# A change to a kernel

A Trainium2 kernel in Tile for eight cores. Each change is traced through the code before it is run; then its result is given, and at the end why.

## The inputs

From the reference program:

~~~python
kernel_name = 'mk_early_fusion_d1_tok_img512_r4_6033d2'
~~~

The reference program's inputs, by name, type and shape, before any split over the cores:

~~~text
x: bfloat16 [64, 3, 224, 224]
txt: bfloat16 [64, 128, 128]
L0_tok_W: bfloat16 [128, 2352]
L0_tok_b: bfloat16 [128]
L0_tok_class_token: bfloat16 [1, 128]
L0_tok_pos_embed: bfloat16 [65, 128]
L0_attn_W_qkv: bfloat16 [128, 256]
L0_attn_gn_qkv_scale: bfloat16 [256]
L0_attn_gn_qkv_bias: bfloat16 [256]
L0_attn_rel_emb: bfloat16 [32, 511]
L0_attn_gn_out_scale: bfloat16 [128]
L0_attn_gn_out_bias: bfloat16 [128]
L0_ffn_Wg: bfloat16 [128, 8]
L0_ffn_W1: bfloat16 [8, 128, 512]
L0_ffn_b1: bfloat16 [8, 512]
L0_ffn_W2: bfloat16 [8, 512, 128]
L0_ffn_b2: bfloat16 [8, 128]
~~~

## The kernel

This version passes the check below.

~~~python
from contextlib import nullcontext
import numpy as np
import ml_dtypes
from concourse import mybir, bass
AF = mybir.ActivationFunctionType
ALU = mybir.AluOpType
AX = mybir.AxisListType
F32 = mybir.dt.float32
I32 = mybir.dt.int32
BF = mybir.dt.bfloat16
L = 193
NT = 25
LI = 200
TK = 97
def input_shard_spec():
    A = ("core_a", "core_b", "hbm")
    return {"x": (A, None, None, None), "txt": (A, None, None)}
def _consts():
    p = np.arange(128)[:, None]
    n = np.arange(128)[None, :]
    ident = (p == n).astype(np.float32)
    cmat = ident - 1.0 / 128
    onesm = np.full((128, 128), 1.0 / 128, np.float32)
    maskq = (np.arange(16)[None, :] == p // 8).astype(np.float32)
    maskz = (((p % 32) // 16) == (np.arange(32)[None, :] % 2)).astype(np.float32)
    fold = np.zeros((128, 4, 2, 32), np.float32)
    r = np.arange(128)
    for hh in range(2):
        fold[r, r // 32, hh, hh * 16 + r % 16] = 1.0
    msub = ident.copy()
    msub[0, :] = -1.0
    msub[:, 0] = 0.0
    cb = np.concatenate([ident, cmat, onesm, maskq, maskz, fold.reshape(128, 256), msub], axis=1)
    g8 = (p // 8 == n // 8) / 8.0
    g4 = (p // 4 == n // 4) / 4.0
    h = (n % 64) // 8
    d = n % 8
    selq = (p == h * 16 + 8 + d).astype(np.float32)
    selk = (p == h * 16 + d).astype(np.float32)
    selb = [(p // 8 == b * 8 + n // 16).astype(np.float32) for b in range(2)]
    masks = (np.arange(8)[None, :] == p % 8).astype(np.float32)
    cf = np.concatenate([g8, g4, selq, selk], axis=1).astype(np.float32)
    cb = np.concatenate([cb] + selb + [masks], axis=1)
    return cb.astype(ml_dtypes.bfloat16), cf
def kernel(tc, ins, outs):
    nc = tc.nc
    out = outs[0]
    V, S, G, T = nc.vector, nc.scalar, nc.gpsimd, nc.tensor
    cb_np, cf_np = _consts()
    cb_d = nc.inline_tensor(cb_np, name="cbf16")
    cf_d = nc.inline_tensor(cf_np, name="cf32")
    with tc.sbuf_pool(name="cst", bufs=1) as cst, \
         tc.sbuf_pool(name="wk", bufs=1) as wk, \
         tc.tile_pool(name="dr", bufs=1, space=bass.MemoryType.DRAM) as dr, \
         tc.psum_pool(name="pa", bufs=3) as pa:
        def atile(shape, dt=F32):
            return pa.tile(shape, dt, name="a", tag="a")
        pq_cm = tc.psum_pool(name="pq", bufs=2)
        pt_cm = tc.psum_pool(name="pt", bufs=3)
        pq, ptp = pq_cm.__enter__(), pt_cm.__enter__()
        mainp = {}
        def ptile(shape, dt=F32):
            return pq.tile(shape, dt, name="q", tag="q")
        def ttile(shape, dt=F32):
            return ptp.tile(shape, dt, name="t", tag="t")
        def htile(shape, dt=F32):
            return mainp["h"].tile(shape, dt, name="h", tag="h")
        ET_ = mybir.EngineType
        man = tc.manual_schedule(engines={ET_.Activation, ET_.SP})
        man.__enter__()
        man_pe = tc.manual_schedule(engines={ET_.PE})
        man_pe.__enter__()
        su = wk
        t0_cm = tc.sbuf_pool(name="t0", bufs=1)
        t0 = t0_cm.__enter__()
        Wn = t0.tile([128, 2352], BF, name="Wn")
        xt = [t0.tile([84, 2, 8, 224], BF, name="xt", tag="xt", bufs=2) for p in range(2)]
        txt = su.tile([128, 8, 128], BF, name="txt")
        cb = cst.tile([128, cb_np.shape[1]], BF, name="cb")
        cf = cst.tile([128, 512], F32, name="cf")
        wn = cst.tile([128, 8, 32], BF, name="wn")
        pos = cst.tile([65, 128], BF, name="pos")
        pr = cst.tile([16, 128], BF, name="pr")
        RX = cst.tile([128, 217], BF, name="RX")
        RVa = t0.tile([128, 16, LI], BF, name="RVa")
        RVb = t0.tile([65, 16, LI], BF, name="RVb")
        RV0 = cst.tile([128, 4, NT, 32], BF, name="RV0")
        RV1 = cst.tile([65, 4, NT, 32], BF, name="RV1")
        W1 = t0.tile([128, 8, 512], BF, name="W1")
        W2 = cst.tile([128, 32, 128], BF, name="W2")
        W1r_ = wk.tile([128, NT, L], BF, name="E", tag="E", bufs=3)
        W1r = W1r_[:].rearrange("p a j -> p (a j)")[:, 0:4096].rearrange("p (e f) -> p e f", e=8)
        wg = cst.tile([128, 8], BF, name="wg")
        rel = ins["L0_attn_rel_emb"]
        nc.sync.dma_start(out=Wn[:], in_=ins["L0_tok_W"][:, :])
        def load_x(p, engs):
            if p >= 2:
                xt.append(t0.tile([84, 2, 8, 224], BF, name="xt", tag="xt", bufs=2))
            for b in range(2):
                for c in range(3):
                    engs[b].dma_start(out=xt[p][28 * c:28 * c + 28, b],
                                      in_=ins["x"][2 * p + b, c].rearrange("(y i) w -> i y w", i=28))
        S.dma_start(out=cb[:], in_=cb_d[:, :])
        load_x(0, (nc.sync, S))
        S.dma_start(out=pos[:], in_=ins["L0_tok_pos_embed"][:, :])
        S.dma_start(out=txt[:], in_=ins["txt"][:].rearrange("b t c -> t b c"))
        nc.sync.dma_start(out=wn[:], in_=ins["L0_attn_W_qkv"][:].rearrange("c (h t) -> c h t", h=8))
        nc.sync.dma_start(out=cf[:], in_=cf_d[:, :])
        G.dma_start(out=pr[0:1, :], in_=ins["L0_tok_class_token"][:, :])
        G.dma_start(out=pr[1:2, :], in_=ins["L0_tok_b"][:].unsqueeze(0))
        for r, nm in ((2, "L0_attn_gn_qkv_scale"), (4, "L0_attn_gn_qkv_bias")):
            v = ins[nm][:].rearrange("(o h t) -> o h t", o=1, h=8)
            dst = pr[r:r + 1, :].rearrange("o (h t) -> o h t", h=8)
            G.dma_start(out=dst[:, :, 0:8], in_=v[:, :, 8:16])
            G.dma_start(out=dst[:, :, 8:16], in_=v[:, :, 0:8])
            G.dma_start(out=pr[r + 1:r + 2, :].rearrange("o (h t) -> o h t", h=8), in_=v[:, :, 16:32])
        G.dma_start(out=pr[6:7, :], in_=ins["L0_attn_gn_out_scale"][:].unsqueeze(0))
        G.dma_start(out=pr[7:8, :], in_=ins["L0_attn_gn_out_bias"][:].unsqueeze(0))
        G.dma_start(out=pr[8:16, :], in_=ins["L0_ffn_b2"][:, :])
        G.dma_start(out=wg[:], in_=ins["L0_ffn_Wg"][:, :])
        for s in range(8):
            nc.sync.dma_start(out=RX[16 * s:16 * s + 16, :],
                        in_=bass.AP(tensor=rel, offset=25 * s, ap=[[511, 16], [1, 217]]))
        load_x(1, (nc.sync, nc.sync))
        def loads_rv():
            nc.sync.dma_start(out=RVa[:], in_=bass.AP(tensor=rel, offset=16 * 511, ap=[[1, 128], [511, 16], [1, LI]]))
            nc.sync.dma_start(out=RVb[:], in_=bass.AP(tensor=rel, offset=16 * 511 + 128, ap=[[1, 65], [511, 16], [1, LI]]))
        def loads_w1():
            nc.sync.dma_start(out=W1[:], in_=ins["L0_ffn_W1"][:].rearrange("e d f -> d e f"))
        def loads_w1r():
            nc.sync.dma_start(out=W1r, in_=bass.AP(tensor=ins["L0_ffn_W1"], offset=0, ap=[[0, 128], [128 * 512, 8], [1, 512]]))
        def loads_w2():
            nc.sync.dma_start(out=W2[:], in_=ins["L0_ffn_W2"][:].rearrange("e (k f) d -> f (e k) d", f=128))
        o = 0
        ident = cb[:, o:o + 128]; o += 128
        cmat = cb[:, o:o + 128]; o += 128
        onesm = cb[:, o:o + 128]; o += 128
        maskq = cb[:, o:o + 16]; o += 16
        maskz = cb[:, o:o + 32]; o += 32
        fold = cb[:, o:o + 256].rearrange("p (q k m) -> p q k m", q=4, k=2); o += 256
        msub = cb[:, o:o + 128]; o += 128
        g8, g4, selq, selk = (cf[:, 128 * k:128 * k + 128] for k in range(4))
        selb = [cb[:, o:o + 128], cb[:, o + 128:o + 256]]
        masks = cb[:, o + 256:o + 264]
        nhalf = cst.tile([128, 4], F32, name="nhalf")
        G.memset(nhalf[:], -0.5)
        ebase = cst.tile([128, 4], F32, name="ebase")
        G.memset(ebase[:], float(np.e))
        onec = cst.tile([128, 1], BF, name="onec")
        G.memset(onec[:], 1.0)
        S.preload_act_table_set("natural_log_exp_and_others")
        eps5 = cst.tile([128, 1], F32, name="eps5")
        eps4 = cst.tile([128, 1], F32, name="eps4")
        G.memset(eps5[:], 1e-5)
        G.memset(eps4[:], 1e-4)
        hT = [cst.tile([128, 2, 194], BF, name=f"hT{p}") for p in range(4)]
        XL = [cst.tile([128, 2, L], BF, name=f"XL{p}") for p in range(4)]
        LREL = [cst.tile([128, 16, LI], BF, name=f"LREL{k}") for k in range(2)]
        LQK = [cst.tile([128, 16, LI], BF, name=f"LQK{p}") for p in range(2)]
        maskqf = cst.tile([128, 16, L], BF, name="maskqf")
        QQ = [cst.tile([128, L], BF, name=f"QQ{p}") for p in range(4)]
        KR = [cst.tile([128, L], BF, name=f"KR{p}") for p in range(4)]
        VP0 = [cst.tile([128, 2, 8, 32], BF, name=f"VP0{p}") for p in range(4)]
        VP1 = [cst.tile([65, 2, 8, 32], BF, name=f"VP1{p}") for p in range(4)]
        for k in range(2):
            V.memset(LREL[k][:].rearrange("p a b -> p (a b)").bitcast(F32), 0.0)
        for p in range(4):
            G.memset(VP0[p][:], 0.0)
            G.memset(VP1[p][:], 0.0)
        for p in range(4):
            G.memset(hT[p][:, :, L:194], 0.0)
        for k in range(2):
            G.memset(LQK[k][:, :, L:LI], 0.0)
        wA = cst.tile([128, 8, 16], BF, name="wA")
        wV = cst.tile([128, 8, 16], BF, name="wV")
        wQ = cst.tile([128, 8, 8], BF, name="wQ")
        wK = cst.tile([128, 8, 8], BF, name="wK")
        G.tensor_copy(wA[:, :, 0:8], wn[:, :, 8:16])
        G.tensor_copy(wA[:, :, 8:16], wn[:, :, 0:8])
        G.tensor_copy(wV[:], wn[:, :, 16:32])
        G.tensor_copy(wQ[:], wn[:, :, 0:8])
        G.tensor_copy(wK[:], wn[:, :, 8:16])
        scr = [dr.tile([2, 128, L], BF, name=f"scr{p}") for p in range(4)]
        hot0 = cst.tile([128, 512], BF, name="hot0")
        V.memset(hot0[:], 0.0)
        def warm(n):
            w = ttile([128, 512])
            for _ in range(n):
                T.matmul(w[:], lhsT=hot0[:, 0:128], rhs=hot0[:], start=True, stop=True)
        warm(10)
        WT = su.tile([84, 28, 128], BF, name="WT")
        Wv = Wn[:].rearrange("h (q j) -> h q j", j=28)
        for k in range(4):
            wp = ttile([128, 1024], BF)
            for j in range(7):
                T.transpose(wp[0:84, 128 * j:128 * j + 128], Wv[:, :, 7 * k + j], ident)
            eng = V.tensor_copy if k % 2 == 0 else S.copy
            eng(WT[:, 7 * k:7 * k + 7, :], wp[0:84, 0:896].rearrange("p (j h) -> p j h", j=7))
        PT = cst.tile([128, 16], F32, name="PT")
        posT = cst.tile([128, 65], F32, name="posT")
        ps = atile([128, 1024], BF)
        T.transpose(ps[:, 0:16], pr[:], ident[0:16, 0:16])
        T.transpose(ps[:, 16:81], pos[:], ident[0:65, 0:65])
        V.tensor_copy(PT[:], ps[:, 0:16])
        V.tensor_copy(posT[:], ps[:, 16:81])
        gos, gob = PT[:, 6:7], PT[:, 7:8]
        b2c = cst.tile([128, 1], F32, name="b2c")
        V.tensor_reduce(out=b2c[:], in_=PT[:, 8:16], axis=AX.X, op=ALU.add)
        V.tensor_scalar(out=b2c[:], in0=b2c[:], scalar1=2.0, scalar2=None, op0=ALU.mult)
        def rsqrt(v, np_, n):
            G.tensor_tensor(out=v, in0=v, in1=nhalf[0:np_, 0:n], op=ALU.pow)
        def prep_a(p):
            h = hT[p]
            tile_ = ttile if p < 2 else ptile
            tp = tile_([128, 1024], BF)
            for b in range(2):
                T.transpose(tp[:, 128 * b:128 * b + 128], txt[:, 2 * p + b, :], ident)
            S.copy(h[:, :, 65:L], tp[:, 0:256].rearrange("p (b t) -> p b t", b=2))
            pt = tile_([128, 2, 64])
            xv = xt[p][:].rearrange("q b y (w j) -> q (b y) w j", j=28)
            for j in range(28):
                T.matmul(pt[:].rearrange("h b (y w) -> h (b y) w", w=8), lhsT=WT[:, j, :], rhs=xv[:, :, :, j],
                         start=(j == 0), stop=(j == 27))
                if p and j % (14 if p == 1 else 7) == (13 if p == 1 else 6):
                    yield
            V.scalar_tensor_tensor(out=h[:, :, 1:65], in0=pt[:], scalar=PT[:, 1:2],
                                   in1=posT[:, 1:65].unsqueeze(1).to_broadcast([128, 2, 64]),
                                   op0=ALU.add, op1=ALU.mult)
            V.tensor_tensor(out=h[:, :, 0:1], in0=PT[:, 0:1].unsqueeze(1).to_broadcast([128, 2, 1]),
                            in1=posT[:, 0:1].unsqueeze(1).to_broadcast([128, 2, 1]), op=ALU.mult)
            yield
            hc = tile_([128, 2, L])
            T.matmul(hc[:], lhsT=cmat, rhs=h[:, :, 0:L], start=True, stop=True)
            sq = su.tile([128, 2, L], BF, name="sq", tag="sq", bufs=1)
            S.activation(sq[:], hc[:], AF.Square)
            yield
            va = tile_([128, 2, L])
            T.matmul(va[:], lhsT=onesm, rhs=sq[:], start=True, stop=True)
            rs = su.tile([128, 2, L], F32, name="rs", tag="rs", bufs=1)
            S.activation(rs[:], va[:], AF.Ln, bias=eps5[:])
            S.activation(rs[:], rs[:], AF.Exp, scale=-0.5)
            xl = XL[p]
            V.tensor_tensor(out=xl[:], in0=hc[:], in1=rs[:], op=ALU.mult)
            yield
        def prep_b(p):
            xl = XL[p]
            def proj(w, rev):
                t = ptile([128, 2, L])
                T.matmul(t[:], lhsT=w[:].rearrange("c h e -> c (h e)"), rhs=xl[:, :, ::-1] if rev else xl[:], start=True, stop=True)
                return t
            st = wk.tile([128, 4, 6], F32, name="st", tag="st", bufs=2)
            mv = wk.tile([128, 4, 3], F32, name="mv", tag="mv", bufs=2)
            for c, w in ((0, wA), (1, wV)):
                t = proj(w, c)
                for b in range(2):
                    V.bn_stats(out=st[:, 2 * c + b], in_=t[:, b])
            for k in range(4):
                V.bn_aggr(out=mv[:, k, 0:2], in_=st[:, k])
            V.tensor_tensor(out=mv[:, :, 2], in0=mv[:, :, 0], in1=mv[:, :, 0], op=ALU.mult)
            yield
            if p:
                yield 'gap'
            gp = ptile([128, 64])
            T.matmul(gp[:, 0:12], lhsT=g8, rhs=mv[:].rearrange("p a b -> p (a b)"), start=True, stop=True)
            gs = wk.tile([128, 4, 3], F32, name="gs", tag="gs", bufs=2)
            V.tensor_copy(gs[:].rearrange("p a b -> p (a b)"), gp[:, 0:12])
            vg = wk.tile([128, 4], F32, name="vg", tag="vg", bufs=2)
            m2 = wk.tile([128, 4], F32, name="m2", tag="m2", bufs=2)
            V.tensor_tensor(out=m2[:], in0=gs[:, :, 0], in1=gs[:, :, 0], op=ALU.mult)
            V.tensor_tensor(out=vg[:], in0=gs[:, :, 1], in1=gs[:, :, 2], op=ALU.add)
            V.scalar_tensor_tensor(out=vg[:], in0=vg[:], scalar=1e-4, in1=m2[:], op0=ALU.add, op1=ALU.subtract)
            if True:
                S.activation(vg[:], vg[:], AF.Ln)
                S.activation(vg[:], vg[:], AF.Exp, scale=-0.5)
            else:
                rsqrt(vg[:], 128, 4)
            ac = wk.tile([128, 4, 2], F32, name="ac", tag="ac", bufs=2)
            V.tensor_tensor(out=ac[:, :, 0].rearrange("p (k b) -> p k b", k=2), in0=vg[:].rearrange("p (k b) -> p k b", k=2),
                            in1=PT[:, 2:4].unsqueeze(2).to_broadcast([128, 2, 2]), op=ALU.mult)
            V.tensor_tensor(out=m2[:], in0=gs[:, :, 0], in1=ac[:, :, 0], op=ALU.mult)
            V.tensor_tensor(out=ac[:, :, 1].rearrange("p (k b) -> p k b", k=2),
                            in0=PT[:, 4:6].unsqueeze(2).to_broadcast([128, 2, 2]),
                            in1=m2[:].rearrange("p (k b) -> p k b", k=2), op=ALU.subtract)
            yield
            if p:
                yield 'gap'
                yield 'gap'
            t = proj(wA, 0)
            qn = su.tile([128, 2, L], BF, name="qn", tag="qn", bufs=2)
            for b in range(2):
                V.tensor_scalar(out=qn[:, b], in0=t[:, b], scalar1=ac[:, b, 0:1], scalar2=ac[:, b, 1:2],
                                op0=ALU.mult, op1=ALU.add)
            nc.sync.dma_start(out=scr[p][:].rearrange("b c t -> c b t"), in_=qn[:])
            if p < 2:
                fill_rel(p)
            gq = ptile([128, 64])
            T.matmul(gq[:, 0:4], lhsT=selq, rhs=ac[:, 0:2].rearrange("p a b -> p (a b)"), start=True, stop=True)
            T.matmul(gq[:, 4:8], lhsT=selk, rhs=ac[:, 0:2].rearrange("p a b -> p (a b)"), start=True, stop=True)
            aq = wk.tile([128, 2, 2], F32, name="aq", tag="aq", bufs=2)
            gqv = gq[:, 0:8].rearrange("p (q b c) -> p q b c", q=2, b=2)
            V.tensor_copy(aq[0:64], gqv[0:64, :, 0])
            V.tensor_copy(aq[64:128], gqv[64:128, :, 1])
            yield
            qk = ptile([128, 2, L])
            for c, w in ((0, wQ), (1, wK)):
                for b in range(2):
                    T.matmul(qk[64 * b:64 * b + 64, c], lhsT=w[:].rearrange("c h e -> c (h e)"),
                             rhs=xl[:, b, ::-1] if c else xl[:, b, :], start=True, stop=True)
            if True:
                S.activation(QQ[p][:], qk[:, 0], AF.Identity, bias=aq[:, 0, 1:2], scale=aq[:, 0, 0:1])
            else:
                V.tensor_scalar(out=QQ[p][:], in0=qk[:, 0], scalar1=aq[:, 0, 0:1], scalar2=aq[:, 0, 1:2], op0=ALU.mult, op1=ALU.add)
            V.tensor_scalar(out=KR[p][:], in0=qk[:, 1], scalar1=aq[:, 1, 0:1], scalar2=aq[:, 1, 1:2], op0=ALU.mult, op1=ALU.add)
            if p < 2:
                fill_qk(p)
            yield
            t = proj(wV, 1)
            vn = su.tile([128, 2, L], BF, name="vn", tag="vn", bufs=2)
            for b in range(2):
                if True:
                    S.activation(vn[:, b], t[:, b], AF.Identity, bias=ac[:, 2 + b, 1:2], scale=ac[:, 2 + b, 0:1])
                else:
                    V.tensor_scalar(out=vn[:, b], in0=t[:, b], scalar1=ac[:, 2 + b, 0:1], scalar2=ac[:, 2 + b, 1:2], op0=ALU.mult, op1=ALU.add)
            yield
            if p:
                yield 'gap'
            vp = ptile([128, 4, 128], BF)
            for b in range(2):
                T.transpose(vp[:, b], vn[:, b, 0:128], ident)
                T.transpose(vp[0:65, 2 + b], vn[:, b, 128:L], ident)
            for b in range(2):
                for (dst, src) in ((VP0[p], vp[:, b]), (VP1[p], vp[0:65, 2 + b])):
                    for hh in range(2):
                        V.tensor_copy(dst[:, b].rearrange("p (g k) m -> p g k m", k=2)[:, :, hh, 16 * hh:16 * hh + 16],
                                      src.rearrange("p (g k d) -> p g k d", k=2, d=16)[:, :, hh])
            yield
        def fill_rel(p):
            for s in range(8):
                ni = min(25, L - 25 * s)
                nc.sync.dma_start(out=LREL[p % 2][16 * s:16 * s + 16, :, 25 * s:25 * s + ni],
                                  in_=scr[p][:, :, 25 * s:25 * s + ni].rearrange("b (h e) t -> e (b h) t", e=16))
        def fill_qk(p):
            (V if p < 2 else G).tensor_tensor(out=LQK[p % 2][:, :, 0:L], in0=QQ[p][:].unsqueeze(1).to_broadcast([128, 16, L]),
                                              in1=maskqf[:], op=ALU.mult)
        G.tensor_copy(maskqf[:], maskq.unsqueeze(2).to_broadcast([128, 16, L]))
        def relayout():
            for dst, src in ((RV0, RVa), (RV1, RVb)):
                for q in range(4):
                    for k in range(2):
                        G.tensor_copy(dst[:, q, :, 16 * k:16 * k + 16],
                                      src[:, :, 50 * q + 25 * k:50 * q + 25 * k + 25].rearrange("j d a -> j a d"))
                    yield
        Es, Ts = {}, {}
        def t_alloc(p):
            ET0 = wk.tile([128, NT, 128], BF, name="ET0", tag="ET0")
            ET1 = wk.tile([65, NT, 128], BF, name="ET1", tag="ET1")
            Z = wk.tile([128, NT, 32], BF, name="Z", tag="Z")
            Ts[p] = (ET0, ET1, Z)
        def chain_tile(p):
            return ttile if p == 0 else atile
        def flip(p, q):
            ET0, ET1, Z = Ts[p]
            E = Es[p]
            n = min(4, NT - 4 * q)
            ep = chain_tile(p)([128, 8, 128], BF)
            for k in range(n):
                T.transpose(ep[:, k], E[:, 4 * q + k, 0:128], ident)
                T.transpose(ep[0:65, 4 + k], E[:, 4 * q + k, 128:L], ident)
            V.tensor_copy(ET0[:, 4 * q:4 * q + n], ep[:, 0:n])
            V.tensor_copy(ET1[:, 4 * q:4 * q + n], ep[0:65, 4:4 + n])
        def wve(p, q):
            ET0, ET1, Z = Ts[p]
            n = min(4, NT - 4 * q)
            wp = chain_tile(p)([128, 4, 32])
            for a in range(4 * q, 4 * q + n):
                for rv, et in ((RV0, ET0), (RV1, ET1)):
                    mv_ = et[:, a].rearrange("p (n s) -> p n s", s=8)
                    for g in range(4):
                        T.matmul(wp[32 * g:32 * g + 32, a - 4 * q].rearrange("p (n k) -> p n k", k=2), lhsT=rv[:, g, a],
                                 rhs=mv_[:, :, 2 * g:2 * g + 2], start=(et is ET0), stop=True,
                                 skip_group_check=True, tile_position=(0, 32 * g))
            V.tensor_tensor(out=Z[:, 4 * q:4 * q + n], in0=wp[:, 0:n],
                            in1=maskz.unsqueeze(1).to_broadcast([128, n, 32]), op=ALU.mult)
        def attn_t(p):
            t_alloc(p)
            for q in range(9):
                if q < 7:
                    flip(p, q)
                if q >= 2:
                    wve(p, q - 2)
                yield
        def first(p):
            lrel = LREL[p % 2][:].rearrange("p n i -> p (n i)").rearrange("p (n a) -> p n a", a=NT)
            lqk = LQK[p % 2][:].rearrange("p n i -> p (n i)").rearrange("p (n a) -> p n a", a=NT)
            E = Es[p] = wk.tile([128, NT, L], BF, name="E", tag="E", bufs=3)
            for g in range(13):
                n = min(2, NT - 2 * g)
                ps = atile([128, 2, L])
                for k in range(n):
                    a = 2 * g + k
                    T.matmul(ps[:, k], lhsT=lrel[:, :, a], rhs=RX[:, a:a + L], start=True, stop=False)
                    T.matmul(ps[:, k], lhsT=lqk[:, :, a], rhs=KR[p][:], start=False, stop=True)
                nm = wk.tile([128, 2], F32, name="nm", tag="nm", bufs=4)
                V.tensor_reduce(out=nm[:, 0:n], in_=ps[:, 0:n], axis=AX.X, op=ALU.max, negate=True)
                for k in range(n):
                    S.activation(E[:, 2 * g + k], ps[:, k], AF.Exp, bias=nm[:, k:k + 1])
                yield
        def attn_out(p, h2, wt):
            gaps = (1, 1, 1)
            tile_ = chain_tile(p)
            ET0, ET1, Z = Ts[p]
            RB = wk.tile([128, 2, LI], F32, name="RB", tag="RB")
            sm = tile_([128, 2, 256])
            for a in range(NT):
                T.matmul(sm[:, 0, a:a + 1], lhsT=ET0[:, a], rhs=onec[:], start=True, stop=False)
                T.matmul(sm[:, 0, a:a + 1], lhsT=ET1[:, a], rhs=onec[0:65], start=False, stop=True)
            rr = wk.tile([128, NT], F32, name="rr", tag="rr", bufs=2)
            V.reciprocal(out=rr[:], in_=sm[:, 0, 0:NT])
            rm = wk.tile([128, 8, NT], BF, name="rm", tag="rm", bufs=1)
            G.tensor_tensor(out=rm[:], in0=rr[:].unsqueeze(1).to_broadcast([128, 8, NT]),
                            in1=masks.unsqueeze(2).to_broadcast([128, 8, NT]), op=ALU.mult)
            yield
            rb = tile_([128, 2, 256])
            for b in range(2):
                T.matmul(rb[:, b, 0:LI], lhsT=selb[b], rhs=rm[:].rearrange("p s a -> p (s a)"), start=True, stop=True)
            V.tensor_copy(RB[:], rb[:, :, 0:LI])
            yield 'av'
            st = wk.tile([128, 2, 6], F32, name="st2", tag="st2", bufs=2)
            mv = wk.tile([128, 2, 3], F32, name="mv2", tag="mv2", bufs=2)
            O = wk.tile([128, 2, LI], F32, name="O", tag="O", bufs=1)
            for b in range(2):
                av = tile_([128, 256])
                avv = av[:, 0:LI].rearrange("p (s a) -> p a s", a=NT)
                for kc in range(2):
                    for hh in range(2):
                        for g in range(4):
                            h = 2 * g + hh
                            lhsT, src = (VP0[p][:, b, h], ET0) if kc == 0 else (VP1[p][:, b, h], ET1)
                            T.matmul(avv[32 * g:32 * g + 32], lhsT=lhsT, rhs=src[:, :, 8 * (b * 8 + h):8 * (b * 8 + h) + 8],
                                     start=(kc == 0 and hh == 0), stop=True,
                                     skip_group_check=True, tile_position=(0, 32 * g))
                for hh in range(2):
                    for q in range(4):
                        for g in range(4):
                            bh = b * 8 + 2 * g + hh
                            T.matmul(avv[32 * g:32 * g + 32, :, 2 * q:2 * q + 2], lhsT=fold[:, q, hh],
                                     rhs=Z[:, :, 2 * bh:2 * bh + 2], start=False, stop=True,
                                     skip_group_check=True, tile_position=(0, 32 * g))
                V.tensor_tensor(out=O[:, b], in0=av[:, 0:LI], in1=RB[:, b], op=ALU.mult)
                V.bn_stats(out=st[:, b], in_=O[:, b, 0:L])
                V.bn_aggr(out=mv[:, b, 0:2], in_=st[:, b])
                yield
            V.tensor_tensor(out=mv[:, :, 2], in0=mv[:, :, 0], in1=mv[:, :, 0], op=ALU.mult)
            yield 'gap'
            gp = tile_([128, 64])
            T.matmul(gp[:, 0:6], lhsT=g4, rhs=mv[:].rearrange("p a b -> p (a b)"), start=True, stop=True)
            gs = wk.tile([128, 2, 3], F32, name="gs2", tag="gs2", bufs=2)
            V.tensor_copy(gs[:].rearrange("p a b -> p (a b)"), gp[:, 0:6])
            vg = wk.tile([128, 2], F32, name="vg2", tag="vg2", bufs=2)
            m2 = wk.tile([128, 2], F32, name="m22", tag="m22", bufs=2)
            V.tensor_tensor(out=m2[:], in0=gs[:, :, 0], in1=gs[:, :, 0], op=ALU.mult)
            V.tensor_tensor(out=vg[:], in0=gs[:, :, 1], in1=gs[:, :, 2], op=ALU.add)
            V.scalar_tensor_tensor(out=vg[:], in0=vg[:], scalar=1e-4, in1=m2[:], op0=ALU.add, op1=ALU.subtract)
            rsqrt(vg[:], 128, 2)
            av_ = wk.tile([128, 2], F32, name="ga", tag="ga", bufs=2)
            cv_ = wk.tile([128, 2], F32, name="gc", tag="gc", bufs=2)
            V.tensor_scalar(out=av_[:], in0=vg[:], scalar1=gos, scalar2=None, op0=ALU.mult)
            V.tensor_tensor(out=m2[:], in0=gs[:, :, 0], in1=av_[:], op=ALU.mult)
            V.tensor_scalar(out=cv_[:], in0=m2[:], scalar1=-1.0, scalar2=gob, op0=ALU.mult, op1=ALU.add)
            yield
            tmp = wk.tile([128, 2, L], F32, name="tmp", tag="tmp", bufs=1)
            for b in range(2):
                V.tensor_scalar(out=tmp[:, b], in0=O[:, b, 0:L], scalar1=av_[:, b:b + 1], scalar2=cv_[:, b:b + 1], op0=ALU.mult, op1=ALU.add)
            V.tensor_tensor(out=h2[:, :, 0:L], in0=tmp[:], in1=hT[p][:, :, 0:L], op=ALU.add)
            V.memset(h2[:, :, L:194], 0.0)
            for _ in range(gaps[0]):
                yield 'gap'
            yield 'ln2'
            tp = tile_([128, 4, 128], BF)
            lg = tile_([128, 64])
            for b in range(2):
                for k in range(2):
                    T.transpose(tp[0:TK, 2 * b + k], h2[:, b, k::2], ident)
                    T.matmul(lg[0:TK, 8 * (2 * b + k):8 * (2 * b + k) + 8], lhsT=h2[:, b, k::2], rhs=wgc[:], start=True, stop=True)
            st4 = wk.tile([128, 4, 6], F32, name="st4", tag="st4", bufs=2)
            mv4 = wk.tile([128, 4, 2], F32, name="mv4", tag="mv4", bufs=2)
            t8 = wk.tile([128, 4, 8], F32, name="t8", tag="t8", bufs=2)
            tps = wk.tile([128, 4, 128], BF, name="tps", tag="tps", bufs=1)
            V.tensor_copy(tps[0:TK], tp[0:TK])
            for k in range(4):
                V.bn_stats(out=st4[0:TK, k], in_=tps[0:TK, k])
            for k in range(4):
                V.bn_aggr(out=mv4[0:TK, k], in_=st4[0:TK, k])
            for k in range(4):
                V.max(out=t8[0:TK, k], in_=lg[0:TK, 8 * k:8 * k + 8])
            vv = wk.tile([128, 4], F32, name="vv", tag="vv", bufs=2)
            V.tensor_scalar(out=vv[0:TK], in0=mv4[0:TK, :, 1], scalar1=1e-5, scalar2=None, op0=ALU.add)
            dl = wk.tile([128, 4], F32, name="dl", tag="dl", bufs=2)
            V.tensor_tensor(out=dl[0:TK], in0=t8[0:TK, :, 1], in1=t8[0:TK, :, 0], op=ALU.subtract)
            rsqrt(vv[0:TK], TK, 4)
            G.tensor_tensor(out=dl[0:TK], in0=dl[0:TK], in1=vv[0:TK, 0:4], op=ALU.mult)
            G.tensor_tensor(out=dl[0:TK], in0=ebase[0:TK], in1=dl[0:TK], op=ALU.pow)
            for _ in range(gaps[1]):
                yield 'gap'
            rp = wk.tile([128, 2, 4], F32, name="rp", tag="rp", bufs=2)
            th = wk.tile([128, 4], F32, name="th", tag="th", bufs=2)
            V.tensor_scalar(out=th[0:TK], in0=dl[0:TK], scalar1=1.0, scalar2=None, op0=ALU.add)
            V.reciprocal(out=th[0:TK], in_=th[0:TK])
            V.tensor_tensor(out=rp[0:TK, 0], in0=th[0:TK], in1=vv[0:TK, 0:4], op=ALU.mult)
            V.tensor_tensor(out=rp[0:TK, 1], in0=rp[0:TK, 0], in1=dl[0:TK], op=ALU.mult)
            wi = wk.tile([128, 2, 4, 128], BF, name="wi", tag="wi", bufs=1)
            V.memset(wi[0:TK, :, :, 0:1], 1.0)
            for i in range(2):
                for k in range(4):
                    V.tensor_scalar(out=wi[0:TK, i, k, 1:128], in0=tps[0:TK, k, 1:128], scalar1=mv4[0:TK, k, 0:1],
                                    scalar2=rp[0:TK, i, k:k + 1], op0=ALU.subtract, op1=ALU.mult)
            for _ in range(gaps[2]):
                yield 'gap'
            wtp = tile_([128, 8, TK + 1], BF)
            for i in range(2):
                for k in range(4):
                    T.transpose(wtp[:, 4 * i + k, 0:TK], wi[0:TK, i, k], ident[0:TK, 0:TK])
            V.tensor_copy(wt[:].rearrange("p i (k t) -> p (i k) t", k=4), wtp[:, :, 0:TK])
            yield
        W1p = cst.tile([128, 8, 512], BF, name="W1p")
        wgc = cst.tile([128, 8], BF, name="wgc")
        def prep_ffn():
            for e in range(8):
                G.tensor_tensor(out=W1p[:, e], in0=W1[:, e], in1=W1r[:, e], op=ALU.subtract)
                yield
            G.dma_start(out=W1p[0:1], in_=ins["L0_ffn_b1"][:].unsqueeze(0))
        NC4 = 4 * TK
        def ffn(p, wt, h2, snd):
            acc = mainp["o"].tile([128, NC4], F32, name="acc", tag="o")
            pend = []
            def mm2(after=None):
                ft, src = pend.pop(0)
                with tc.issue_after(after) if after is not None else nullcontext():
                    T.matmul(acc[:], lhsT=W2[:, ft], rhs=src, start=(ft == 0), stop=(ft == 31))
            for ft in range(32):
                hp = htile([128, 2, 512])
                for i in range(2):
                    mm1 = T.matmul(hp[:, i, 0:NC4], lhsT=W1p[:, ft // 4, 128 * (ft % 4):128 * (ft % 4) + 128], rhs=wt[:, i], start=True, stop=True)
                if len(pend) > 2:
                    mm2(mm1.ins)
                hb = ff.tile([128, 2, NC4], BF, name="hb", tag="hb", bufs=5)
                S.activation(hb[:], hp[:, :, 0:NC4], AF.Gelu)
                hs = ff.tile([128, NC4], BF, name="hs", tag="hs", bufs=5)
                (V if ft % (8 if p < 2 else 2) == 1 else G).tensor_tensor(out=hs[:], in0=hb[:, 0], in1=hb[:, 1], op=ALU.add)
                pend.append((ft, hs[:]))
                yield
            while pend:
                mm2()
            oT = ff.tile([128, 2, 2, TK], BF, name="oT", tag="oT", bufs=2)
            V.scalar_tensor_tensor(out=oT[:].rearrange("p b k t -> p (b k) t"), in0=acc[:].rearrange("p (k t) -> p k t", k=4), scalar=b2c[:],
                                   in1=h2p(h2),
                                   op0=ALU.add, op1=ALU.add)
            op = atile([128, 4, 128], BF)
            for k in range(4):
                T.transpose(op[0:TK, k], oT[:, k // 2, k % 2], ident)
            V.tensor_copy(snd[:], op[0:TK].rearrange("p k c -> p (k c)"))
            yield
        hperm = {}
        def h2p(h2):
            return hperm[id(h2)][:]
        def store(p, snd, rcv):
            with tc.collective(replica_groups=[list(range(8))], shared_outs=[rcv[:]], sems=1) as cc:
                (sem,) = cc.sems
                inc = cc.remote_dma_broadcast_einops(rcv[:], snd[:], remote_sem=sem, repeat="R p f -> S p R f")
                cc.wait_inc(sem, inc, acquire=[rcv[:]])
            ov = out[:].rearrange("(r q) t c -> q t r c", q=8)
            for b in range(2):
                src = rcv[:, :, 256 * b:256 * b + 256]
                dst = ov[2 * p + b]
                nc.sync.dma_start(out=dst[0:192].rearrange("(t k) r c -> t r k c", k=2).rearrange("t r k c -> t r (k c)"), in_=src[0:96])
                nc.sync.dma_start(out=dst[192:193], in_=src[96:97, :, 0:128])
        def run(*gens):
            gens = [iter(g) for g in gens]
            while gens:
                for g in list(gens):
                    try:
                        next(g)
                    except StopIteration:
                        gens.remove(g)
        def mix(main, side, ratio):
            acc = 0.0
            side_live = True
            for _ in main:
                acc += ratio
                while acc >= 1.0 and side_live:
                    acc -= 1.0
                    try:
                        next(side)
                    except StopIteration:
                        side_live = False
        h2s = [cst.tile([128, 2, 194], BF, name=f"h2_{p}") for p in range(3)]
        hps = [cst.tile([128, 4, TK], BF, name=f"hp_{p}") for p in range(3)]
        wts = [cst.tile([128, 2, NC4], BF, name=f"wt_{p}") for p in range(3)]
        for k in range(3):
            hperm[id(h2s[k])] = hps[k]
        def rest(p):
            yield from attn_out(p, h2s[p % 3], wts[p % 3])
            h2 = h2s[p % 3]
            for b in range(2):
                G.tensor_copy(hps[p % 3][:, 2 * b:2 * b + 2, :], h2[:, b].rearrange("p (t k) -> p k t", k=2))
            done.add(p)
            yield
        held = []
        def until(g, mark):
            held.append(g)
            for x in g:
                yield x
                if x == mark:
                    return
        def seq(*gens):
            for g in gens:
                yield from g
        def gap(n):
            for _ in range(n):
                yield
        def filler(p):
            fill_rel(p)
            fill_qk(p)
            yield
        def both(*gens):
            live = [iter(g) for g in gens]
            while live:
                for y in list(live):
                    try:
                        yield next(y)
                    except StopIteration:
                        live.remove(y)
        def slow(g, n):
            for x in g:
                for _ in range(n):
                    yield x
        done = set()
        ps = ttile([128, 64])
        T.matmul(ps[:, 0:8], lhsT=cmat, rhs=wg[:], start=True, stop=True)
        V.tensor_copy(wgc[:], ps[:, 0:8])
        run(prep_a(0))
        load_x(2, (nc.sync, nc.sync))
        loads_rv()
        run(prep_b(0), prep_a(1))
        loads_w1()
        run(relayout(), prep_b(1))
        loads_w1r()
        load_x(3, (nc.sync, nc.sync))
        def drain(g):
            for _ in g:
                pass
        prep2 = seq(prep_a(2), prep_b(2))
        pf = prep_ffn()
        mix(first(0), prep2, 1.5)
        drain(prep2)
        drain(pf)
        fill_rel(2)
        fill_qk(2)
        loads_w2()
        prep3 = seq(prep_a(3), prep_b(3))
        chain0 = seq(attn_t(0), rest(0))
        mix(first(1), both(prep3, chain0), 2.2)
        drain(prep3)
        fill_rel(3)
        fill_qk(3)
        mix(seq(first(2), first(3)), chain0, 0.8)
        drain(chain0)
        t0_cm.__exit__(None, None, None)
        man_pe.__exit__(None, None, None)
        pt_cm.__exit__(None, None, None)
        pq_cm.__exit__(None, None, None)
        ph_cm = tc.psum_pool(name="ph", bufs=2)
        mainp["h"] = ph_cm.__enter__()
        po_cm = tc.psum_pool(name="po", bufs=1)
        mainp["o"] = po_cm.__enter__()
        ff_cm = tc.sbuf_pool(name="ff", bufs=1, reuse_waits="tile")
        ff = ff_cm.__enter__()
        def chain():
            for p in range(1, 4):
                yield from attn_t(p)
                yield from rest(p)
        side = chain()
        for p in range(4):
            while p not in done:
                next(side)
            snd = ff.tile([TK, 512], BF, name="snd", tag="snd", bufs=2)
            mix(ffn(p, wts[p % 3], h2s[p % 3], snd), side, (1, 1, 1, 1)[p])
            rcv = ff.tile([TK, 8, 512], BF, name="rcv", tag="rcv", bufs=2)
            store(p, snd, rcv)
        ff_cm.__exit__(None, None, None)
        po_cm.__exit__(None, None, None)
        ph_cm.__exit__(None, None, None)
        man.__exit__(None, None, None)
~~~

## The check

Each version is built for the chip and then run in the instruction-level simulator with its race detector on. The run must end, and the outputs must be finite and agree with the reference within bounds. A version can fail by a data race, a semaphore race, a deadlock, NaN or inf, wrong values, a read of memory that it has not written, or a refusal by the build. The simulator fills memory that was never written with NaN and refuses most reads of bytes that still belong to an earlier tile. Tile gives a tile its slot at its first write; tiles of one tag take their slots in the order in which the code first writes them, while other ready work may be reordered; a deadlock over slots is found when the kernel is built. The race detector takes semaphore waits and drains, with what follows from them, as order. Queue order serves between TensorE's matmuls and transposes, except in the row-tile case below; on another engine it does not order a compute instruction's write after an earlier compute instruction's read, whatever the distance. It also counts as data races, when nothing orders them, two engines on one PSUM bank and 32-partition quadrant, reads included; two matmuls from different row tiles of one tiling mode into one bank and quadrant; and two Pool instructions in which different Q7 cores both read or both write the same 16 partitions, the cores being counted from each operand's start partition. A wait on an engine's compute instruction covers its earlier compute instructions. Most reads of SBUF or PSUM bytes last written under another tensor's name are refused, padding included.

## Change 1, to the kernel above

~~~diff
--- before.py
+++ after.py
@@ -211,7 +211,7 @@
             G.tensor_tensor(out=v, in0=v, in1=nhalf[0:np_, 0:n], op=ALU.pow)
         def prep_a(p):
             h = hT[p]
-            tile_ = ttile if p < 2 else ptile
+            tile_ = ttile
             tp = tile_([128, 1024], BF)
             for b in range(2):
                 T.transpose(tp[:, 128 * b:128 * b + 128], txt[:, 2 * p + b, :], ident)
@@ -258,8 +258,6 @@
                 V.bn_aggr(out=mv[:, k, 0:2], in_=st[:, k])
             V.tensor_tensor(out=mv[:, :, 2], in0=mv[:, :, 0], in1=mv[:, :, 0], op=ALU.mult)
             yield
-            if p:
-                yield 'gap'
             gp = ptile([128, 64])
             T.matmul(gp[:, 0:12], lhsT=g8, rhs=mv[:].rearrange("p a b -> p (a b)"), start=True, stop=True)
             gs = wk.tile([128, 4, 3], F32, name="gs", tag="gs", bufs=2)
@@ -282,9 +280,6 @@
                             in0=PT[:, 4:6].unsqueeze(2).to_broadcast([128, 2, 2]),
                             in1=m2[:].rearrange("p (k b) -> p k b", k=2), op=ALU.subtract)
             yield
-            if p:
-                yield 'gap'
-                yield 'gap'
             t = proj(wA, 0)
             qn = su.tile([128, 2, L], BF, name="qn", tag="qn", bufs=2)
             for b in range(2):
@@ -322,8 +317,6 @@
                 else:
                     V.tensor_scalar(out=vn[:, b], in0=t[:, b], scalar1=ac[:, 2 + b, 0:1], scalar2=ac[:, 2 + b, 1:2], op0=ALU.mult, op1=ALU.add)
             yield
-            if p:
-                yield 'gap'
             vp = ptile([128, 4, 128], BF)
             for b in range(2):
                 T.transpose(vp[:, b], vn[:, b, 0:128], ident)
@@ -641,29 +634,51 @@
         run(prep_a(0))
         load_x(2, (nc.sync, nc.sync))
         loads_rv()
-        run(prep_b(0), prep_a(1))
-        loads_w1()
-        run(relayout(), prep_b(1))
-        loads_w1r()
-        load_x(3, (nc.sync, nc.sync))
+        def heat(n, k):
+            for _ in range(n):
+                w = atile([128, 512])
+                for _ in range(k):
+                    T.matmul(w[:], lhsT=hot0[:, 0:128], rhs=hot0[:], start=True, stop=True)
+                yield
         def drain(g):
             for _ in g:
                 pass
-        prep2 = seq(prep_a(2), prep_b(2))
+        def fill(p):
+            fill_rel(p)
+            fill_qk(p)
+            return
+            yield
+        def call(f):
+            f()
+            return
+            yield
+        run(prep_b(0), prep_a(1), heat(6, 2))
+        loads_w1()
+        run(relayout(), prep_b(1), prep_a(2), heat(7, 2))
+        loads_w1r()
+        load_x(3, (nc.sync, nc.sync))
         pf = prep_ffn()
-        mix(first(0), prep2, 1.5)
+        pa3 = prep_a(3)
+        prep2 = seq(prep_b(2), prep_b(3))
+        chain0 = seq(attn_t(0), slow(rest(0), 2))
+        def main():
+            for k, x in enumerate(seq(first(0), fill(2), call(loads_w2), first(1))):
+                yield
+                if k % 2 == 1:
+                    next(prep2, None)
+                if k < 13 and k % 2 == 0:
+                    next(pa3, None)
+                    next(pf, None)
+                if k == 12:
+                    drain(pa3)
+                    drain(pf)
+                if k > 13:
+                    next(chain0, None)
+        drain(main())
         drain(prep2)
-        drain(pf)
-        fill_rel(2)
-        fill_qk(2)
-        loads_w2()
-        prep3 = seq(prep_a(3), prep_b(3))
-        chain0 = seq(attn_t(0), rest(0))
-        mix(first(1), both(prep3, chain0), 2.2)
-        drain(prep3)
         fill_rel(3)
         fill_qk(3)
-        mix(seq(first(2), first(3)), chain0, 0.8)
+        mix(seq(first(2), first(3)), chain0, 1.0)
         drain(chain0)
         t0_cm.__exit__(None, None, None)
         man_pe.__exit__(None, None, None)
~~~

### Trace

1. The diff, in order.
 - `prep_a`: `tile_ = ttile` for every p. PSUM tag "t" (3 slots) now also serves p = 2, 3 in place of tag "q" (2 slots).
 - `prep_b`: four `yield 'gap'` lines go, so only the interleaving moves.
 - New `heat`: matmuls of `hot0` into tag "a" (3 slots). New `fill` and `call` are lazy generators.
 - `run` calls: `heat(6, 2)` joins the first. `prep_a(2)` and `heat(7, 2)` join the second.
 - New `main()`: steps `first(0)`, `fill(2)`, `loads_w2`, `first(1)`, with `prep2`, `pa3`, `pf` and `chain0` as sides. It touches LREL, LQK, scr, XL and E slots.
 - `chain0` uses `slow(rest(0), 2)`; the last `mix` ratio becomes 1.0.

2. Names and generators. `fill`, `call`, `main` and `pa3` are defined before use, `drain` is moved above its callers, and `slow` and `seq` precede the changed block. `fill` and `call` have a `yield` after `return`, so their bodies run when `seq` reaches them and produce no step. Therefore `enumerate` gives k = 0..12 for the 13 yields of `first(0)`, and k = 13..25 for `first(1)`.

3. Does `prep_b(2)` finish before `fill(2)` reads `scr[2]` and `QQ[2]`? With gaps removed `prep_b` yields after mv, ac, aq, QQ/KR, vn and VP: six. `next(prep2, None)` runs at odd k: 1, 3, 5, 7, 9, 11, which is six calls. At k = 11 the VP copies have been issued. `fill(2)` executes when the generator is advanced past k = 12. The `dma_start(out=scr[p]...)` came at k = 5 and `QQ[p]` at k = 7, so both precede their reads in program order and Tile makes the waits.

4. Does `prep_b(3)` start before `XL[3]` is written? `prep_a` at p = 3 yields at j = 6, 13, 20, 27, then after h, after sq, after xl: seven. `next(pa3, None)` runs at k = 0, 2, ..., 12: seven, and `drain(pa3)` follows at k = 12. `prep_b(3)` is entered by the seventh call on `prep2`, at k = 13. `XL[3]` is written before it is read. For p = 2, `XL[2]` is complete because `run(relayout(), prep_b(1), prep_a(2), heat(7, 2))` returns only when all four end.

5. Does `fill` overwrite LREL or LQK that a `first` still reads? `fill(2)` writes index 0, and `first(0)` has issued all its matmuls by k = 12. `first(1)` uses index 1. `prep_b(3)` skips its own fill because of `if p < 2`. `fill_rel(3)` and `fill_qk(3)` come after `drain(main())`, hence after all of `first(1)`, and after `drain(prep2)`. The DMA waits are on reads issued earlier, so SP in program order cannot block itself there.

6. PE is under manual schedule, so a slot that a PE write waits for must not be one that only a later PE instruction frees. Tag "t": one `prep_a` holds at most hc and va together, two of three slots. `prep_a(1)` runs in the first `run`, `prep_a(2)` in the second, `pa3` ends at k = 12, and `chain0` first runs at k = 14. No two users of "t" overlap. In `attn_out(0)` the maximum is tp and lg, two slots, consumed within one step.

7. Tag "q": now only `prep_b`, one p at a time since `run(prep_b(0), ...)`, `run(..., prep_b(1), ...)` and `seq(prep_b(2), prep_b(3))` are sequential. Each step holds at most two tiles and reads them in that step. Dropping the gaps merely shortens the distance; the reads by VectorE and ScalarE remain tracked accesses. Closed without a cycle.

8. Tag "a": `heat` writes a [128, 512] fp32 tile, 2 KiB, one bank, with two `start=True, stop=True` matmuls that nobody reads. `hot0` was zeroed by `V.memset`. Both writes are TensorE with the full array, in queue order; the Trainium skill's PSUM page says matmuls start and complete in program order. The heats end before `first(0)` takes "a". An unread tile's release depends only on its matmuls.

9. E slots (3): W1r at `loads_w1r`, then E0, E1, E2, E3. E2 takes W1r's slot: readers are the eight subtractions of `prep_ffn`, seven stepped and the last by `drain(pf)` at k = 12, before `first(2)`. E3 takes E0's slot: E0 is read by `flip(0, 0..6)`, on calls one to seven of `chain0`, at k = 14..20. `first(3)` comes later. The live set is then E1, E2, E3, which fits.

10. xt slots (2): `load_x(2)` takes xt[0]'s slot after `run(prep_a(0))`; `load_x(3)` takes xt[1]'s after `prep_a(1)`. `prep_a(2)` in the second `run` reads xt[2], loaded on SP ahead of `loads_rv` and of every `fill_rel`. `pa3` is lazy, and xt[3] is appended before its first step. No read finds a missing tile.

11. SBUF tags with one buffer: sq and rs belong to successive `prep_a`s that do not overlap; ET0, ET1 and Z are taken by p = 0 and next by p = 1 after `drain(chain0)`. Tags qn, vn, st, mv, gs, vg, m2, ac, aq have two buffers and a single running `prep_b`; `attn_out` uses other tags (st2, mv2, gs2).

12. `chain0` inputs: RV0/RV1 come from `relayout` in the second `run`, Es[0] is complete at k = 12, VP0/VP1 at p = 0 from the first `run`, and wgc before it. `slow` repeats yields only; `done.add(0)` is reached before the final yield, and `drain(chain0)` guarantees it, so the later `while p not in done` loop is unchanged. `loads_w2` is called once, ahead of `ffn`.

13. Pool and SP neighbours: `fill_qk(2)` and the subtractions start at partition 0, so each core keeps its own partitions. On SP the order is `fill_rel(2)`, W2, then the qn store for p = 3 at k = 17; none of these is awaited by a PE instruction that precedes it.

14. Weighing. The riskiest new access is `prep_b(3)` reading `XL[3]` with `fill(2)` reading `scr[2]`; the line `if k == 12: drain(pa3)` and six odd steps before it close both with no margin to spare but correctly. Slot liveness stays within bounds for t, q, a, E and xt. No fault stands, so the forecast is a pass.

Verdict before the run: it passes the check (chance of passing: 88 in 100).

### Result

The version passed the check.

## Why change 1 passed

A near version read memory that it had not written, or went out of bounds:

~~~text
concourse.bass_interp.WorkerFailure: Worker process crashed during simulation: 1 (exit code 1), 2 (exit code 1), 3 (exit code 1), 4 (exit code 1), 5 (exit code 1), 6 (exit code 1), 7 (exit code 1), 8 (exit code 1)
Worker 1 raised RuntimeError: Attempt to read data for sbuf tensor QQ2_200 (id: 44) accessed memory that's uninitialized
(The other workers' errors are in this exception's `raised`, and on stderr.)
~~~

From that version to this one:

~~~diff
--- before.py
+++ after.py
@@ -259,6 +259,4 @@
             V.tensor_tensor(out=mv[:, :, 2], in0=mv[:, :, 0], in1=mv[:, :, 0], op=ALU.mult)
             yield
-            if p:
-                yield 'gap'
             gp = ptile([128, 64])
             T.matmul(gp[:, 0:12], lhsT=g8, rhs=mv[:].rearrange("p a b -> p (a b)"), start=True, stop=True)
@@ -283,7 +281,4 @@
                             in1=m2[:].rearrange("p (k b) -> p k b", k=2), op=ALU.subtract)
             yield
-            if p:
-                yield 'gap'
-                yield 'gap'
             t = proj(wA, 0)
             qn = su.tile([128, 2, L], BF, name="qn", tag="qn", bufs=2)
@@ -323,6 +318,4 @@
                     V.tensor_scalar(out=vn[:, b], in0=t[:, b], scalar1=ac[:, 2 + b, 0:1], scalar2=ac[:, 2 + b, 1:2], op0=ALU.mult, op1=ALU.add)
             yield
-            if p:
-                yield 'gap'
             vp = ptile([128, 4, 128], BF)
             for b in range(2):
~~~

The deciding dependency is `fill(2)`, which reads `scr[2]` and `QQ[2]`. It runs when `seq` advances past k = 12. Before that, `main()` calls `next(prep2, None)` only at k = 1, 3, 5, 7, 9, 11, which is six calls.

In this version `prep_b(2)` takes six steps. The qn store into `scr[2]` is issued in the third (k = 5) and the `S.activation(QQ[p][:], ...)` in the fourth (k = 7), so both precede `fill(2)`.

With the four `yield 'gap'` lines there are ten steps. The sixth call issues the qn store and aq, and QQ would come in the seventh, at k = 13. By then `fill_qk(2)` has been issued and reads `QQ[2]` with no earlier write. That is the message's "QQ2_200 ... uninitialized", while `scr[2]` had been written. The gaps before QQ decide it; the gap after vn lies past QQ.

The rule comes from the code and the message: Tile orders a read only behind writes already traced, so generator stepping fixes who writes first. The starting kernel keeps the gaps safely because `drain(prep2)` stands before `fill_rel(2)` and `fill_qk(2)`.

On a chip. No chip run of this version is shown, and a pass in the simulator leaves that open.

The trace in hindsight. The forecast was right, and step 3 decided it: six yields, six odd calls, QQ at k = 7, read after k = 12. That is the count the near version fails.

Step 14 is false for `fill(2)` in "close both with no margin to spare": `QQ[2]` is written in the fourth of the six calls and `scr[2]` in the third, so two and three calls are spare. For `XL[3]` the words hold: it is written at k = 12 and `prep_b(3)` is entered at k = 13. Step 14 also names `XL[3]` and `scr[2]` as the riskiest reads, where the near run broke on `QQ[2]`.

The pass settles the slot questions of steps 6 to 9. No step rested on left-out lines.

To carry over. When a change replaces a drain with counted `next` calls, count the generator's yields, gaps included, up to the write that a later statement reads, and compare with the calls made before that statement is traced.
